# A change to a kernel

A Trainium2 kernel in Tile for eight cores. Each change is traced through the code before it is run; then its result is given, and at the end why.

## The inputs

From the reference program:

~~~python
kernel_name = 'mk_recurrent_d1_jaxref_r4_dbd21a'
_drawn_inputs = setup_float32
def setup_float32(seed: int=0):
    np.random.seed(seed)
    _w = jnp.asarray
    def _L0_attn_setup():
        import jax, jax.numpy as jnp
        import numpy as np
        K_FACTOR = 0.5
        key = jax.random.key(0)
        k1, k2, k3, k4 = jax.random.split(key, 4)
        B, S, H, I = (1, 512, 1024, 2752)
        x = jax.random.normal(k1, (B, S, H), dtype=jnp.float32)
        w_gate = jax.random.normal(k2, (I, H), dtype=jnp.float32) * 0.02
        w_up = jax.random.normal(k3, (I, H), dtype=jnp.float32) * 0.02
        w_down = jax.random.normal(k4, (H, I), dtype=jnp.float32) * 0.02
        return {'x': x, 'w_gate': w_gate, 'w_up': w_up, 'w_down': w_down}
    _L0_attn_in = _L0_attn_setup()
    def _L0_ffn_setup():
        import jax, jax.numpy as jnp
        import numpy as np
        D = 1024
        F = 2752
        B, S = (4, 512)
        key = jax.random.key(0)
        k_x, k_g, k_u, k_d = jax.random.split(key, 4)
        scale = 0.02
        return {'x': jax.random.normal(k_x, (B, S, D), dtype=jnp.float32), 'W_gate': jax.random.normal(k_g, (F, D), dtype=jnp.float32) * scale, 'W_up': jax.random.normal(k_u, (F, D), dtype=jnp.float32) * scale, 'W_down': jax.random.normal(k_d, (D, F), dtype=jnp.float32) * scale}
    _L0_ffn_in = _L0_ffn_setup()
    _d = {'L0_attn_x': _L0_attn_in['x'], 'L0_attn_w_gate': _L0_attn_in['w_gate'], 'L0_attn_w_up': _L0_attn_in['w_up'], 'L0_attn_w_down': _L0_attn_in['w_down'], 'L0_ffn_W_gate': _L0_ffn_in['W_gate'], 'L0_ffn_W_up': _L0_ffn_in['W_up'], 'L0_ffn_W_down': _L0_ffn_in['W_down']}
    _x0 = _d['L0_attn_x']
    _d['L0_attn_x'] = jax.random.normal(jax.random.fold_in(jax.random.key(0), 1), (4, 512, 1024), dtype=_x0.dtype)
    del _x0
    return _d
def setup_float32(seed=0):
    import zlib
    import numpy as np
    out = dict(_drawn_inputs(seed))
    spreads = {}
    factors = {}
    for name, (base, spread) in spreads.items():
        noise = np.random.default_rng([zlib.crc32(name.encode()), seed]).standard_normal(out[name].shape)
        drawn = base * np.exp(spread * noise) if base else spread * noise
        out[name] = jnp.asarray(drawn.astype(out[name].dtype))
    for name, factor in factors.items():
        out[name] = (out[name] * factor).astype(out[name].dtype)
    return out
def setup_inputs():
    return {k: jnp.asarray(v).astype(jnp.bfloat16) for k, v in setup_float32(0).items()}
~~~

## The kernel

This version passes the check below.

~~~python
import concourse.bass as bass
from concourse import mybir
from concourse.libnrt import PhysicalAddress, get_dma_mask_from_physical, logical_to_physical_core_id
from concourse.masks import make_identity
F32 = mybir.dt.float32
BF = mybir.dt.bfloat16
F16 = mybir.dt.float16
U16 = mybir.dt.uint16
A = mybir.AluOpType
AF = mybir.ActivationFunctionType
E = mybir.EngineType
ALL = ("core_a", "core_b", "hbm")
D = 1024
I = 2752
W = I // 8
KEEP = I - I // 2
NB = 22
NP = NB * 128
Q = I // 4
WIN = W - 32
REST = 88
PIECES = {
    0: ((0, 32), (32, 32), (64, 32), (96, 32), (128, 64), (192, 64), (256, 88)),
    1: ((0, 64), (64, 64), (128, 128), (256, 88)),
}
CHUNKS = ((0, 8), (8, 8), (16, 6))
STORES = ((0, 0, 512), (0, 512, 512), (1, 0, 256), (1, 256, 256), (1, 512, 256), (1, 768, 256))
ROUNDS = ((0, 0, 512), (0, 512, 512), (1, 0, 256), (1, 256, 256), (1, 512, 256), (1, 768, 128), (1, 896, 128))
RG = [list(range(8))]
MATS = ["L0_attn_w_gate", "L0_attn_w_up", "L0_ffn_W_gate", "L0_ffn_W_up", "L0_ffn_W_down", "L0_attn_w_down"]
def input_shard_spec():
    spec = {name: (ALL, None) for name in MATS if "W_gate" not in name and "W_up" not in name}
    spec["L0_attn_x"] = (("core_a", "core_b"), "hbm", None)
    return spec
def kernel(tc, ins, outs):
    nc = tc.nc
    x = ins["L0_attn_x"]
    out = outs[0]
    SYNC = mybir.DependencyInfo(mybir.DependencyClass.Sync, mybir.DependencyReason.DATA)
    with (
        tc.sbuf_pool(name="sb", bufs=1) as sb,
        tc.psum_pool(name="ps", bufs=1) as ps,
    ):
        ident = sb.tile([128, 128], BF, name="ident")
        make_identity(nc, ident[:])
        eps = sb.tile([128, 1], F32, name="eps")
        nc.vector.memset(eps[:], 1e-5)
        xs = sb.tile([128, 2, D], BF, name="xs")
        xnT = sb.tile([128, 2, 8, 128], BF, name="xnT")
        hT = sb.tile([128, 16, 256], BF, name="hT")
        hTr = sb.tile([128, 2, 128, 6], BF, name="hTr")
        hTa = sb.tile([128, 2, 128, NB], BF, name="hTa")
        sk = sb.tile([128, 4 * NP], BF, name="sk", tag="sk", bufs=1)
        s = [sk[:, t * NP:(t + 1) * NP] for t in range(2)]
        key = [sk[:, (2 + t) * NP:(3 + t) * NP].bitcast(F16) for t in range(2)]
        kb = [key[t].bitcast(U16) for t in range(2)]
        turned = [sk[:, (2 + t) * NP:(3 + t) * NP] for t in range(2)]
        send_a = sb.tile([128, 4 * I], BF, name="send_a", tag="sendA", bufs=1)
        hr = sb.tile([128, 2, 6 * 128], BF, name="hr")
        send_d = [sb.tile([128, NB * 128], BF, name=f"send_d{i}") for i in range(2)]
        nat = {}
        slots = {}
        last_tr = {}
        def by_rank(ap):
            return ap.rearrange("p (r f) -> p r f", r=8)
        def load_rows(m, a0, a1, engines=(nc.sync,), after=None):
            if m not in nat:
                nat[m] = sb.tile([128, 11 * 256], BF, name=f"nat{m}", tag="nat", bufs=2)
            w = ins[MATS[m]]
            if m < 2 and a1 - a0 == 1:
                r0 = 32 * a0 if a0 < 10 else WIN
                nc.sync.dma_start(out=nat[m][:, 256 * a0:256 * a1],
                                  in_=w[r0:r0 + 32, :].rearrange("i (b d) -> b i d", b=4))
                return
            for b in range(4):
                eng = engines[b * len(engines) // 4]
                part = nat[m][32 * b:32 * b + 32, :]
                cols = slice(256 * b, 256 * b + 256)
                if m == 5:
                    d_ = [eng.dma_start(out=part[:, 0:4 * Q].rearrange("i (a r k) -> i a r k", a=4, r=2)[:, :, r, :],
                                        in_=w[:, W * (4 * r + b):W * (4 * r + b + 1)].rearrange("(a i) k -> i a k", i=32))
                          for r in range(2)]
                elif m == 4:
                    o = part[:, 0:4 * Q].rearrange("i (a k) -> i a k", a=4)
                    d_ = [eng.dma_start(out=o[:, :, d0:d0 + dn], in_=w[:, s0:s0 + dn].rearrange("(a i) k -> i a k", i=32))
                          for d0, s0, dn in ((0, 512 * b, 512), (512, 2048 + 2 * REST * b, 2 * REST))]
                elif m >= 2:
                    wv = w[0:2048, :].rearrange("(u k) d -> k u d", u=8)
                    d_ = [eng.dma_start(out=part[:, 0:2 * D].rearrange("i (u d) -> i u d", u=8), in_=wv[bass.ds(offs[0], 32), :, cols])]
                    o = part[:, 2 * D:2 * D + 768].rearrange("i (a d) -> i a d", a=3)
                    rows = w[bass.ds(offs[1], REST), cols]
                    rows = bass.AP(rows.tensor, rows.offset, [[D, 32], [28 * D, 3], [1, 256]], runtime_checks=rows.runtime_checks)
                    d_.append(eng.dma_start(out=o, in_=rows))
                else:
                    v = part.rearrange("i (a d) -> i a d", a=11)
                    n = min(a1, 10)
                    d_ = []
                    if a0 < n:
                        d_.append(eng.dma_start(out=v[:, a0:n, :], in_=w[32 * a0:32 * n, cols].rearrange("(a i) d -> i a d", i=32)))
                    if a1 == 11:
                        d_.append(eng.dma_start(out=v[:, 10, :], in_=w[WIN:W, cols]))
                if after is not None:
                    for q in d_:
                        tc.add_manual_dep(q.ins, after.ins.name, SYNC, reason="load order")
        def send_ap(m, i):
            if m >= 4:
                k0, n = CHUNKS[i]
                return send_d[m - 4][:, k0 * 128:(k0 + n) * 128]
            if m >= 2:
                o = m * I + i * D
                return send_a[:, o:o + (D if i < 2 else 8 * REST)]
            off, w = PIECES[m][i]
            return send_a[:, m * I + off * 8:m * I + (off + w) * 8]
        def turn(m, i):
            if m == 5:
                k0, n = CHUNKS[i]
                iv = nat[m][:, 0:4 * Q].rearrange("p (a r k) -> p r a k", a=4, r=2)
                ov = send_d[1][:].rearrange("p (c r a d) -> p r a c d", r=2, a=4, d=32)
                c0, c1 = k0 // 2, min((k0 + n) // 2, 10)
                for r in range(2):
                    last_tr[m, i] = nc.vector.transpose(
                        ov[:, r, :, c0:c1, :], iv[:, r, :, 32 * c0:32 * c1].rearrange("p a (c i) -> p a c i", i=32))
                    if i == 2:
                        last_tr[m, i] = nc.vector.transpose(ov[:, r, :, 10, :], iv[:, r, :, WIN:W])
                return
            if m == 4:
                k0, n = CHUNKS[i]
                iv = nat[m][:, 0:4 * Q].rearrange("p (a k) -> p a k", a=4)
                ov = send_d[0][:].rearrange("p (c a d) -> p a c d", a=4, d=32)
                if i < 2:
                    last_tr[m, i] = nc.vector.transpose(
                        ov[:, :, k0:k0 + n, :], iv[:, :, 32 * k0:32 * (k0 + n)].rearrange("p a (c i) -> p a c i", i=32))
                    return
                for r in range(2):
                    o = 512 + REST * r
                    nc.vector.transpose(ov[:, :, 16 + r:20:2, :], iv[:, :, o:o + 64].rearrange("p a (c i) -> p a c i", i=32))
                    last_tr[m, i] = nc.vector.transpose(ov[:, :, 20 + r, :], iv[:, :, o + REST - 32:o + REST])
                return
            if m >= 2 and i == 2:
                sv = send_ap(m, i).rearrange("p (c f) -> p c f", c=8)
                nv = nat[m][:, 2 * D:2 * D + 768].rearrange("p (a c d) -> p a c d", a=3, c=8)
                for a in range(3):
                    last_tr[m, i] = nc.vector.transpose(sv[:, :, 28 * a:28 * a + 32], nv[:, a])
                return
            if m >= 2:
                sv = send_ap(m, i).rearrange("p (c b i) -> p b c i", c=8, b=4)
                nv = nat[m][:, 0:2 * D].rearrange("p (b j c d) -> p j b c d", b=4, j=2, c=8)[:, i]
                last_tr[m, i] = nc.vector.transpose(sv, nv)
                return
            off, w = PIECES[m][i]
            sv = send_ap(m, i).rearrange("p (c f) -> p c f", c=8)
            nv = nat[m][:].rearrange("p (a c d) -> p a c d", a=11, d=32)
            nfull = w // 32
            a0 = off // 32
            last_tr[m, i] = nc.vector.transpose(sv[:, :, 0:32 * nfull].rearrange("p c (a i) -> p a c i", i=32), nv[:, a0:a0 + nfull])
            if w % 32:
                last_tr[m, i] = nc.vector.transpose(sv[:, :, w - 32:w], nv[:, 10])
        def slot_tile(name):
            return sb.tile([128, 8 * D], BF, name=name, tag="slot", bufs=6)
        def width(m, i):
            if m >= 4:
                return CHUNKS[i][1] * 128
            return D if i < 2 else 8 * REST
        def send_piece(cc, k, sem):
            inc = cc.remote_dma_broadcast_einops(slots[k], send_ap(*k), remote_sem=sem, repeat="R p f -> S p R f")
            cc.wait_inc(sem, inc, acquire=[slots[k]])
        def gather(m):
            tiles = [slot_tile(f"slot{m}_{i}") for i in range(3)]
            for i in range(3):
                slots[m, i] = by_rank(tiles[i][:, 0:8 * width(m, i)])
            with tc.collective(replica_groups=RG, shared_outs=[u[:] for u in tiles], sems=3) as cc:
                for i in (2, 0, 1) if m < 4 else range(3):
                    send_piece(cc, (m, i), cc.sems[i])
        dump = [hTa[:, t].rearrange("p j k -> p (j k)") for t in range(2)]
        cand = sb.tile([128, 1], F32, name="cand")
        cnt = sb.tile([128, 1], F32, name="cnt")
        stp = sb.tile([128, 1], F32, name="stp")
        nb = sb.tile([128, 1], F32, name="nb")
        sm = sb.tile([128, 1], F32, name="sm")
        sg1 = sb.tile([128, 1], F32, name="sg1")
        thr = sb.tile([128, 2], F32, name="thr")
        half = sb.tile([128, 1], F32, name="half")
        its = [iter(range(15)), iter(range(15))]
        def constants():
            nc.vector.memset(cand[:], 16384.0)
            nc.vector.memset(nb[:], 0.5 - 16384.0)
            nc.vector.memset(half[:], 0.5 + NP - I)
            for t in range(2):
                nc.gpsimd.memset(hr[:, t, 4 * 128:6 * 128].rearrange("p (r i) -> p r i", i=32)[:, :, 0:8], 0.0)
            for v in s + kb:
                nc.gpsimd.memset(v[:, 10 * 256:NP].rearrange("p (r i) -> p r i", i=32)[:, :, 0:8], 0)
        def search_dve():
            it = next(its[0])
            step = 8192.0 / (1 << it)
            nc.vector.tensor_scalar(dump[0], kb[0], cand[:], None, A.is_ge, A.add, accum_out=cnt[:])
            if it < 14:
                nc.vector.tensor_scalar(stp[:], cnt[:], float(KEEP), 2 * step, A.is_ge, A.mult)
                nc.vector.scalar_tensor_tensor(cand[:], stp[:], -step, cand[:], A.add, A.add)
            else:
                nc.vector.tensor_scalar(stp[:], cnt[:], float(KEEP), -1.0, A.is_ge, A.add)
                nc.vector.tensor_tensor(thr[:, 0:1], stp[:], cand[:], A.add)
        def search_act():
            it = next(its[1])
            step = 8192.0 / (1 << it)
            nc.scalar.activation(dump[1], kb[1], AF.Sign, bias=nb[:], accum_out=sm[:])
            nc.scalar.activation(sg1[:], sm[:], AF.Sign, bias=half[:])
            if it < 14:
                nc.scalar.activation(nb[:], sg1[:], AF.Identity, bias=nb[:], scale=-step)
        def search_end():
            nc.vector.tensor_scalar(stp[:], sg1[:], 0.0, -0.5, A.is_gt, A.add)
            nc.vector.tensor_tensor(thr[:, 1:2], stp[:], nb[:], A.subtract)
        st = [sb.tile([128, 2, 6], F32, name=f"st{t}") for t in range(2)]
        mv = [sb.tile([128, 2], F32, name=f"mv{t}") for t in range(2)]
        rs = [sb.tile([128, 1], F32, name=f"rs{t}") for t in range(2)]
        xn = [sb.tile([128, D], BF, name=f"xn{t}", tag="xn", bufs=2) for t in range(2)]
        def ln_stats(t, j):
            nc.vector.bn_stats(st[t][:, j, :], xs[:, t, j * 512:(j + 1) * 512])
            if j == 0:
                return
            nc.vector.bn_aggr(mv[t][:], st[t][:].rearrange("p a b -> p (a b)"))
            nc.scalar.activation(rs[t][:], mv[t][:, 1:2], AF.Sqrt, bias=eps[:])
        def ln_apply(t):
            nc.vector.reciprocal(rs[t][:], rs[t][:])
            nc.vector.tensor_scalar(xn[t][:].rearrange("p (c b d) -> p b c d", b=4, d=32),
                                    xs[:, t, :].rearrange("p (b c d) -> p b c d", b=4, d=32),
                                    mv[t][:, 0:1], rs[t][:], A.subtract, A.mult)
        def x_transposes(t):
            for h in range(2):
                p = ps.tile([128, 4, 128], BF, name="tpx", tag="tp", bufs=2)
                for c in range(4):
                    nc.tensor.transpose(p[:, c, :], xn[t][:, (4 * h + c) * 128:(4 * h + c + 1) * 128], ident[:])
                o, v = xnT[:, t, 4 * h:4 * h + 4].bitcast(F32), p[:].bitcast(F32)
                nc.scalar.copy(o, v)
        def warm(n):
            p = ps.tile([128, 512], F32, name="warm", tag="mm", bufs=6)
            for i in range(n):
                nc.tensor.matmul(p[:, 0:128], lhsT=ident[:], rhs=ident[:], start=True, stop=True)
        def nop():
            pass
        def leave(m, off, w, r0, r1, t, p):
            pv = p[:, 0:(r1 - r0) * w].rearrange("p (r f) -> p r f", f=w)
            nf = w // 32
            def parts(ap):
                v = ap.rearrange("p (c r i) -> p r c i", r=8, i=32)
                yield v[:, r0:r1, off // 32:off // 32 + nf, :], pv[:, :, 0:32 * nf].rearrange("p r (c i) -> p r c i", i=32)
                if w % 32:
                    yield v[:, r0:r1, 10, 8:32], pv[:, :, 32 * nf:w]
            if m == 0:
                for o, v in parts(s[t]):
                    nc.scalar.activation(o, v, AF.Silu)
                for o, v in parts(key[t]):
                    ev[tuple(place)] = nc.scalar.activation(o, v, AF.Silu)
            else:
                for o, v in parts(s[t]):
                    ev[tuple(place)] = nc.vector.tensor_tensor(o, v, o, A.mult)
            fill()
        def hidden(m, i, ts=(0, 1), middle=None, held=None):
            off, w = PIECES[m][i]
            sv = slots[m, i].rearrange("p r (c f) -> p r c f", c=8)
            per = min(8, 512 // w)
            for r0 in range(0, 8, per):
                r1 = min(8, r0 + per)
                n = (r1 - r0) * w
                for t in ts:
                    p = ps.tile([128, 512], F32, name="mm", tag="mm", bufs=6)
                    for c in range(8):
                        if c == 4 and middle:
                            middle()
                        nc.tensor.matmul(p[:, 0:n], lhsT=xnT[:, t, c, :],
                                         rhs=sv[:, r0:r1, c, :], start=(c == 0), stop=(c == 7))
                    if held is None:
                        leave(m, off, w, r0, r1, t, p)
                    else:
                        held.append((m, off, w, r0, r1, t, p))
        def magnitudes(t):
            nc.vector.tensor_scalar(kb[t], kb[t], 0x7FFF, None, A.bitwise_and)
        def ffn(m, i):
            k0, n = CHUNKS[i]
            for q in range(0, n, 2):
                p = ps.tile([128, 512], F32, name="mm", tag="mm", bufs=6)
                for r in range(2):
                    for c in range(8):
                        nc.tensor.matmul(p[:, r * 256:(r + 1) * 256], lhsT=slots[m, i][:, q + r, c * 128:(c + 1) * 128],
                                         rhs=xnT[:, :, c, :], start=(c == 0), stop=(c == 7))
                hv = hT[:, k0 + q:k0 + q + 2, :].rearrange("p a b -> p (a b)")
                if m == 2:
                    ev[tuple(place)] = nc.scalar.activation(hv, p[:], AF.Silu)
                else:
                    ev[tuple(place)] = nc.vector.tensor_tensor(hv, p[:], hv, A.mult)
                fill()
        def ffn_rest(m):
            sv = slots[m, 2].rearrange("p r (c f) -> p r c f", c=8)
            for t in range(2):
                for r0, r1 in ((0, 5), (5, 8)):
                    n = (r1 - r0) * REST
                    p = ps.tile([128, 512], F32, name="mm", tag="mm", bufs=6)
                    for c in range(8):
                        nc.tensor.matmul(p[:, 0:n], lhsT=xnT[:, t, c, :],
                                         rhs=sv[:, r0:r1, c, :], start=(c == 0), stop=(c == 7))
                    pv = p[:, 0:n].rearrange("p (r f) -> p r f", f=REST)
                    v = hr[:, t].rearrange("p (c r i) -> p r c i", r=8, i=32)[:, r0:r1]
                    for o, q in ((v[:, :, 0:2, :], pv[:, :, 0:64].rearrange("p r (c i) -> p r c i", i=32)),
                                 (v[:, :, 2, 8:32], pv[:, :, 64:REST])):
                        if m == 2:
                            ev[tuple(place)] = nc.scalar.activation(o, q, AF.Silu)
                        else:
                            ev[tuple(place)] = nc.vector.tensor_tensor(o, q, o, A.mult)
                    fill()
        def mask(t, i):
            c = slice(i * NP // 2, (i + 1) * NP // 2)
            nc.vector.scalar_tensor_tensor(s[t][:, c], kb[t][:, c], thr[:, t:t + 1], s[t][:, c], A.is_ge, A.mult)
        def turn_blocks(dst, src):
            nc.vector.transpose(dst.rearrange("p (q j k) -> p k q j", q=4, j=32), src.rearrange("p (k q i) -> p k q i", q=4, i=32))
        def spread(dst, src):
            n = src.shape[2] // 4
            for e in range(4):
                for q in range(4):
                    b = (q + e) % 4
                    o = dst[32 * q:32 * q + 32, :, 32 * b:32 * b + 32, :].rearrange("p t j k -> p t (j k)")
                    v = src[32 * b:32 * b + 32, :, q * n:(q + 1) * n]
                    if e:
                        nc.sync.dma_start(out=o, in_=v)
                    else:
                        nc.scalar.copy(o.bitcast(F32), v.bitcast(F32))
        S0, S1 = search_dve, search_act
        def T(m, i):
            return lambda: turn(m, i)
        def late(m, i):
            def call():
                turn(m, i)
                tc.add_manual_dep(last_tr[m, i].ins, ev[tuple(place)].ins.name, SYNC, reason="send order")
            return call
        hrt = {}
        def flip_rest():
            hrt[0] = sb.tile([128, 11 * 256], BF, name="hrt", tag="nat", bufs=2)[:, 0:12 * 128].rearrange("p (t x) -> p t x", t=2)
            for t in range(2):
                turn_blocks(hrt[0][:, t], hr[:, t])
            spread(hTr, hrt[0])
        def flip(t):
            def call():
                turn_blocks(turned[t], s[t])
                spread(hTa[:, t:t + 1], turned[t].rearrange("p (t x) -> p t x", t=1))
            return call
        def M(t, i):
            return lambda: mask(t, i)
        plan = {
            (0, 4): [late(0, 6)], (0, 7): [T(1, 0)], (0, 11): [late(1, 1), T(1, 2), T(1, 3)],
            (1, 0): [S1], (1, 1): [T(2, 2)], (1, 2): [S1, S0], (1, 3): [T(2, 0)], (1, 4): [S1], (1, 5): [T(2, 1)],
            (1, 6): [S1, S0], (1, 8): [S1, S0], (1, 10): [S1, S0],
            (2, 0): [S1, T(3, 2)], (2, 1): [T(3, 0)], (2, 2): [S1], (2, 3): [T(3, 1)], (2, 4): [S1, S0], (2, 5): [S0],
            (2, 6): [S1, S0], (2, 7): [S0, T(4, 0)], (2, 8): [S1, S0], (2, 9): [T(4, 1), S0], (2, 10): [S1, S0], (2, 11): [T(4, 2)],
            (3, 0): [S1, S0], (3, 1): [S0], (3, 2): [S1, S0], (3, 3): [flip_rest], (3, 4): [S1, S0], (3, 5): [M(0, 0)],
            (3, 6): [M(0, 1), T(5, 0)], (3, 7): [search_end],
        }
        place = [0, 0]
        ev = {}
        def stage(m):
            place[:] = [m, 0]
        def fill():
            for call in plan.pop(tuple(place), []):
                call()
            place[1] += 1
        with tc.manual_schedule(engines={E.PE, E.DVE, E.Activation}):
            first = [slot_tile(f"first{u}") for u in range(6)]
            for m in range(2):
                for i, (off, w) in enumerate(PIECES[m]):
                    o = 64 * (off % 128)
                    slots[m, i] = by_rank(first[3 * m + off // 128][:, o:o + 64 * w])
            load_rows(0, 0, 1)
            for j in range(2):
                nc.sync.dma_start(out=xs[:, 0, j * 512:(j + 1) * 512], in_=x[0, 0:128, j * 512:(j + 1) * 512])
            load_rows(0, 1, 2)
            nc.sync.dma_start(out=xs[:, 1, :], in_=x[0, 128:256, :])
            load_rows(0, 2, 3)
            load_rows(0, 3, 4)
            with tc.collective(replica_groups=RG, shared_outs=[u[:] for u in first], sems=11) as cc:
                warm(36)
                turn(0, 0)
                send_piece(cc, (0, 0), cc.sems[0])
                ln_stats(0, 0)
                ln_stats(0, 1)
                turn(0, 1)
                send_piece(cc, (0, 1), cc.sems[1])
                load_rows(0, 4, 10, after=last_tr[0, 1])
                load_rows(0, 10, 11)
                ln_apply(0)
                x_transposes(0)
                warm(6)
                ln_stats(1, 0)
                ln_stats(1, 1)
                turn(0, 2)
                send_piece(cc, (0, 2), cc.sems[2])
                ln_apply(1)
                turn(0, 3)
                send_piece(cc, (0, 3), cc.sems[3])
                for i in range(4, 6):
                    turn(0, i)
                    send_piece(cc, (0, i), cc.sems[i])
                load_rows(1, 0, 11, after=last_tr[0, 5])
                stage(0)
                held = []
                hidden(0, 0, (0,), held=held)
                hidden(0, 1, (0,), held=held, middle=lambda: x_transposes(1))
                for group in held:
                    leave(*group)
                constants()
                hidden(0, 0, (1,))
                hidden(0, 1, (1,))
                hidden(0, 2)
                hidden(0, 3)
                send_piece(cc, (0, 6), cc.sems[6])
                pid = nc.sync.partition_id()
                offs = [32 * pid, 2 * REST * (pid % 4) + REST * (pid // 4) + 2048]
                load_rows(2, 0, 3, after=last_tr[0, 6])
                hidden(0, 4)
                send_piece(cc, (1, 0), cc.sems[7])
                hidden(0, 5)
                send_piece(cc, (1, 1), cc.sems[8])
                send_piece(cc, (1, 2), cc.sems[9])
                send_piece(cc, (1, 3), cc.sems[10])
                hidden(0, 6)
            magnitudes(1)
            magnitudes(0)
            stage(1)
            hidden(1, 0)
            hidden(1, 1)
            load_rows(3, 0, 3, after=ev[1, 2])
            hidden(1, 2)
            gather(2)
            hidden(1, 3)
            stage(2)
            ffn_rest(2)
            load_rows(4, 0, 4, after=ev[2, 0])
            gather(3)
            ffn(2, 0)
            ffn(2, 1)
            load_rows(5, 0, 4, after=ev[2, 8])
            stage(3)
            ffn_rest(3)
            ffn(3, 0)
            gather(4)
            ffn(3, 1)
            assert not plan
            flip(0)()
            turn(5, 1)
            mask(1, 0)
            mask(1, 1)
            turn(5, 2)
            gather(5)
            flip(1)()
            g = {}
            o16 = [sb.tile([128, D], BF, name=f"o16_{t}", tag="xn", bufs=2) for t in range(2)]
            ov = out[:, :, :].rearrange("a b d -> (a b) d").rearrange("(r t p) d -> t p r d", t=2, p=128)
            def down(m, lhs, cs, wn, p, ks):
                for k in ks:
                    j = k // 8
                    wv = slots[m, j].rearrange("p r (b d) -> p r b d", d=128)[:, cs // 128:(cs + wn) // 128, k - 8 * j, :]
                    nc.tensor.matmul(p[:, 0:wn], lhsT=lhs(k), rhs=wv, start=(k == 0), stop=(k == NB - 1))
            def acc():
                return ps.tile([128, 512], F32, name="mm", tag="mm", bufs=6)
            def ffn_down(jobs):
                ps_ = [acc() for _ in jobs]
                for (t, cs), p in zip(jobs, ps_):
                    down(4, lambda k: hT[:, k, t * 128:(t + 1) * 128], cs, 512, p, range(16))
                for (t, cs), p in zip(jobs, ps_):
                    down(4, lambda k: hTr[:, t, :, k - 16], cs, 512, p, range(16, NB))
                    g[t, cs] = sb.tile([128, 512], F32, name=f"g{t}_{cs}", tag="g", bufs=4)
                    nc.scalar.activation(g[t, cs][:], p[:], AF.Silu)
            def far(k, rank):
                return k + 2 if rank >= 4 and k >= len(ROUNDS) - 2 else k
            def attn_down(t, cs, wn):
                p = acc()
                down(5, lambda k: hTa[:, t, :, k], cs, wn, p, range(NB))
                hs = slice(cs, cs + wn)
                gv = g[t, cs // 512 * 512][:, cs % 512:cs % 512 + wn]
                nc.vector.tensor_tensor(gv, p[:, 0:wn], gv, A.mult)
                nc.vector.tensor_tensor(o16[t][:, hs], gv, xs[:, t, hs], A.add)
            ffn_down([(0, 0), (0, 512), (1, 0), (1, 512)])
            land = [sb.tile([128, 4 * NP], BF, name="land0", tag="sk", bufs=1),
                    sb.tile([128, 4 * I], BF, name="land1", tag="sendA", bufs=1)]
            recvs = [by_rank(land[t][:, 8 * c0:8 * (c0 + wid)]) for t, c0, wid in STORES]
            with tc.collective(replica_groups=RG, shared_outs=[land[0][:], land[1][:]], sems=len(ROUNDS) + 2) as cc:
                for t, cs, wn in ROUNDS:
                    attn_down(t, cs, wn)
                for arm in tc.SwitchCoreId([E.Pool, E.SP], n=128):
                    rank = arm.logical % 8
                    home = arm.logical - rank
                    masks = [get_dma_mask_from_physical(logical_to_physical_core_id(home + r), logical_to_physical_core_id(home))
                             for r in range(8)]
                    if rank == 0:
                        cc.wait_entry_barrier(synchronizes=[u[:] for u in land])
                    for recv, (t, s0, n) in zip(recvs, STORES):
                        parts = [(k, c0 - s0, w) for k, (u, c0, w) in enumerate(ROUNDS) if u == t and s0 <= c0 < s0 + n]
                        if rank:
                            pa = PhysicalAddress.from_phys(logical_to_physical_core_id(home), node_id=arm.pa.node_id)
                            for k, o, w in parts:
                                cc.remote_dma(recv[:, rank, o:o + w], o16[t][:, s0 + o:s0 + o + w], remote_sem=cc.sems[far(k, rank)],
                                              pid=pa.pnc, routing_id=pa.rid, dma_engine_mask=masks[rank])
                        else:
                            nc.sync.dma_start(out=ov[t][:, 0, s0:s0 + n], in_=o16[t][:, s0:s0 + n])
                            for r0, r1 in ((1, 4), (4, 8)) if s0 == 768 else ((1, 8),):
                                for k, o, w in parts:
                                    cc.wait_inc(cc.sems[far(k, r0)], sum(u.bit_count() for u in masks[r0:r1]), acquire=[recv[:, r0:r1, o:o + w]])
                                nc.sync.dma_start(out=ov[t][:, r0:r1, s0:s0 + n], in_=recv[:, r0:r1, :])
~~~

## The check

Each version is built for the chip and then run in the instruction-level simulator with its race detector on. The run must end, and the outputs must be finite and agree with the reference within bounds. A version can fail by a data race, a semaphore race, a deadlock, NaN or inf, wrong values, a read of memory that it has not written, or a refusal by the build. The simulator fills memory that was never written with NaN and refuses most reads of bytes that still belong to an earlier tile. Tile gives a tile its slot at its first write; tiles of one tag take their slots in the order in which the code first writes them, while other ready work may be reordered; a deadlock over slots is found when the kernel is built.

## Change 1, to the kernel above

~~~diff
--- before.py
+++ after.py
@@ -24,7 +24,7 @@
     1: ((0, 64), (64, 64), (128, 128), (256, 88)),
 }
 CHUNKS = ((0, 8), (8, 8), (16, 6))
-STORES = ((0, 0, 512), (0, 512, 512), (1, 0, 256), (1, 256, 256), (1, 512, 256), (1, 768, 256))
+STORES = ((0, 0, 512), (0, 512, 512), (1, 0, 256), (1, 256, 256), (1, 512, 256), (1, 768, 128), (1, 896, 128))
 ROUNDS = ((0, 0, 512), (0, 512, 512), (1, 0, 256), (1, 256, 256), (1, 512, 256), (1, 768, 128), (1, 896, 128))
 RG = [list(range(8))]
 MATS = ["L0_attn_w_gate", "L0_attn_w_up", "L0_ffn_W_gate", "L0_ffn_W_up", "L0_ffn_W_down", "L0_attn_w_down"]
@@ -498,7 +498,7 @@
                                               pid=pa.pnc, routing_id=pa.rid, dma_engine_mask=masks[rank])
                         else:
                             nc.sync.dma_start(out=ov[t][:, 0, s0:s0 + n], in_=o16[t][:, s0:s0 + n])
-                            for r0, r1 in ((1, 4), (4, 8)) if s0 == 768 else ((1, 8),):
+                            for r0, r1 in ((1, 4), (4, 8)) if s0 == 896 else ((1, 8),):
                                 for k, o, w in parts:
                                     cc.wait_inc(cc.sems[far(k, r0)], sum(u.bit_count() for u in masks[r0:r1]), acquire=[recv[:, r0:r1, o:o + w]])
                                 nc.sync.dma_start(out=ov[t][:, r0:r1, s0:s0 + n], in_=recv[:, r0:r1, :])
~~~

### Trace

1. The diff, in order.
 - Hunk 1: `STORES` goes from six entries to seven. `(1, 768, 256)` becomes `(1, 768, 128)` and `(1, 896, 128)`. It touches the last entries of `recvs`, which are views of `land[1]` (tag `sendA`), and the loop `zip(recvs, STORES)`.
 - Hunk 2: the split `((1, 4), (4, 8))` moves from `s0 == 768` to `s0 == 896`. It touches rank 0's waits on `cc.sems` and its stores to `ov`.

2. Shapes of the receive views. `land[t][:, 8 * c0:8 * (c0 + wid)]` gives columns 6144 to 7168 for c0 = 768 and 7168 to 8192 for c0 = 896. Each holds 8 ranks of 128 columns. `land[1]` has 4 * 2752 = 11008 columns, so both fit, and they do not overlap each other or the 512 entry (4096 to 6144).

3. The `parts` lists. For (0, 0, 512), k = 0, o = 0, w = 512. For (1, 256, 256), k = 3, o = 0, w = 256. For (1, 768, 128), the test `768 <= c0 < 896` keeps only k = 5, with o = 0 and w = 128. For (1, 896, 128) it keeps k = 6, with o = 0 and w = 128. Every round is in exactly one store, so no piece is sent twice or dropped.

4. Sender side: which semaphore does each rank raise? The line is `remote_sem=cc.sems[far(k, rank)]`, and `far` returns `k + 2 if rank >= 4 and k >= len(ROUNDS) - 2`. `ROUNDS` has 7 entries, so the threshold is k >= 5. At k = 5, ranks 1, 2, 3 raise `sems[5]` and ranks 4 to 7 raise `sems[7]`. At k = 6, ranks 1 to 3 raise `sems[6]` and ranks 4 to 7 raise `sems[8]`. With `sems=len(ROUNDS) + 2` = 9, index 8 exists. `far` is not in the diff.

5. Receiver side, early stores. For k = 0 to 4 the range is (1, 8), and `far(k, 1)` = k. All seven senders raise `sems[k]`, and the wait asks for the sum of `masks[1:8]` bit counts. The amounts agree.

6. Receiver side, store (1, 768, 128). Now `s0 == 896` is false, so the range is the single pair (1, 8). The wait is on `cc.sems[far(5, 1)]` = `sems[5]`, for the sum of bit counts over ranks 1 to 7. Can `sems[5]` reach that? By step 4 only ranks 1 to 3 raise it. Ranks 4 to 7 raise `sems[7]`. The amount due from those four ranks never arrives on `sems[5]`, whatever the schedule. A mask with no bits would carry no transfer, so their share is not zero.

7. Could another increment make up the difference? `sems[5]` is named only through `far`, and `far` yields 5 only for k = 5 with rank below 4. Each sender issues one `remote_dma` for k = 5. No other increment in this collective reaches it. The Trainium skill's page on debugging hangs lists an unsatisfiable semaphore wait among the usual causes of a kernel-level hang.

8. Receiver side, store (1, 896, 128). The pairs (1, 4) and (4, 8) wait on `far(6, 1)` = 6 and `far(6, 4)` = 8, with matching sums. These are consistent with step 4, but this store comes after the blocked wait in code order. `sems[7]` is never waited on at all.

9. Output addressing. `ov[t][:, r0:r1, s0:s0 + n]` with n = 128 and `recv[:, r0:r1, :]` both have shape (128, ranks, 128). Rank 0's own `o16[t][:, s0:s0 + n]` matches too. Nothing is out of bounds, and no operand form is new.

10. Weighing. The views, parts and stores hold together. The single fault is the wait of step 6: rank 0 asks `sems[5]` for seven ranks' increments while three ranks supply it. It does not depend on timing. Early reading of data is not the symptom, because the wait is too strong rather than too weak. The orphaned `sems[7]` could draw a complaint about its unconsumed increments, but the unreachable wait is certain from the printed lines. The forecast is that rank 0 stalls for ever at the 768 store and the run does not end.

Verdict before the run: it deadlocks (chance of passing: 3 in 100).

### Result

The version deadlocked.

~~~text
concourse.bass_interp.DeadlockException: Deadlock detected!
 Core 0 deadlocked waiting for Sem97 (barrier_Pool_Activation_PE_DVE_SP_release), sem=0 is_ge 1 in instruction I-6194
 Core 0 deadlocked waiting for Sem97 (barrier_Pool_Activation_PE_DVE_SP_release), sem=0 is_ge 1 in instruction I-6196
~~~

## Why change 1 failed

Another version passed the same check. Against the failing version:

~~~diff
--- before.py
+++ after.py
@@ -467,7 +467,7 @@
                     g[t, cs] = sb.tile([128, 512], F32, name=f"g{t}_{cs}", tag="g", bufs=4)
                     nc.scalar.activation(g[t, cs][:], p[:], AF.Silu)
             def far(k, rank):
-                return k + 2 if rank >= 4 and k >= len(ROUNDS) - 2 else k
+                return k + 1 if rank >= 4 and k == len(ROUNDS) - 1 else k
             def attn_down(t, cs, wn):
                 p = acc()
                 down(5, lambda k: hTa[:, t, :, k], cs, wn, p, range(NB))
@@ -479,7 +479,7 @@
             land = [sb.tile([128, 4 * NP], BF, name="land0", tag="sk", bufs=1),
                     sb.tile([128, 4 * I], BF, name="land1", tag="sendA", bufs=1)]
             recvs = [by_rank(land[t][:, 8 * c0:8 * (c0 + wid)]) for t, c0, wid in STORES]
-            with tc.collective(replica_groups=RG, shared_outs=[land[0][:], land[1][:]], sems=len(ROUNDS) + 2) as cc:
+            with tc.collective(replica_groups=RG, shared_outs=[land[0][:], land[1][:]], sems=len(ROUNDS) + 1) as cc:
                 for t, cs, wn in ROUNDS:
                     attn_down(t, cs, wn)
                 for arm in tc.SwitchCoreId([E.Pool, E.SP], n=128):
~~~

With `s0 == 896` as the split test, the store `(1, 768, 128)` uses the single range `(1, 8)`. For k = 5 rank 0 then announces on `cc.sems[far(5, 1)]`, which is `sems[5]`, the sum of `masks[1:8]` bit counts. The senders use `far(k, rank)`, and `k >= len(ROUNDS) - 2` holds at k = 5, so ranks 4 to 7 raise `sems[7]`. Only ranks 1 to 3 raise `sems[5]`; the announced count cannot be reached on any schedule.

`cc.wait_inc` itself executes nothing. The later `dma_start` that reads `recv[:, 1:8, :]` needs the count, and every announced count is waited for at the kernel's end. The message names only core 0's barrier release, `Sem97` at 0, not the semaphore that starves; the arithmetic makes `sems[5]` the cause, and an engine stuck behind it likely keeps the barrier from being released.

The repair's `k == len(ROUNDS) - 1` moves only ranks 4 to 7 at k = 6 to the extra semaphore, `sems[7]`, so all seven senders raise `sems[5]`. That is a cure. The count `len(ROUNDS) + 1` follows, since `sems[8]` is no longer used. In the original kernel the split at `s0 == 768` covered both k = 5 and k = 6.

The missing increments are missing on a chip too: the Trainium skill's page on debugging hangs lists unsatisfiable semaphore waits as a cause.

The trace in hindsight. Step 6 decided it, with step 7 excluding any other increment of `sems[5]`. Recounted: indices 5 and 7 at k = 5, 6 and 8 at k = 6, nine semaphores, receive columns 6144 to 7168 and 7168 to 8192 of 11008, all as stated. Step 8 speaks of a store "after the blocked wait"; what blocks is the dependent store and the final wait, as `cc.wait_inc` executes nothing. That mechanism was not printed, and the outcome is the same. Step 10's doubt about unconsumed increments on `sems[7]` was not what the message reports; whether they would draw a complaint alone is not run.

To carry over. When a change regroups which pieces one wait covers, list for every semaphore which ranks raise it and which sum is announced on it, and check that the helper that picks the semaphore splits at the same piece as the wait loop.
